# A change to a kernel

A Trainium2 kernel in Tile for eight cores. Each change is traced through the code before it is run; then its result is given, and at the end why.

## The inputs

From the reference program:

~~~python
kernel_name = 'mk_seq_preln_d2_jaxref_r4_a160ed'
~~~

The reference program's inputs, by name, type and shape, before any split over the cores:

~~~text
L0_attn_x: bfloat16 [2, 2048, 256]
L0_attn_Wqkv: bfloat16 [768, 256]
L0_attn_Wproj: bfloat16 [256, 256]
L0_attn_bproj: bfloat16 [256]
L0_ffn_gate_w: bfloat16 [8, 256]
L0_ffn_w1: bfloat16 [8, 256, 256]
L0_ffn_w3: bfloat16 [8, 256, 256]
L0_ffn_w2: bfloat16 [8, 256, 256]
L1_attn_Wq: bfloat16 [256, 256]
L1_attn_Wk: bfloat16 [256, 256]
L1_attn_Wv: bfloat16 [256, 256]
L1_attn_Wo: bfloat16 [256, 256]
L1_ffn_centroid: bfloat16 [8, 256]
L1_ffn_Wg: bfloat16 [8, 256, 684]
L1_ffn_bg: bfloat16 [8, 684]
L1_ffn_W1: bfloat16 [8, 256, 684]
L1_ffn_b1: bfloat16 [8, 684]
L1_ffn_W2: bfloat16 [8, 684, 256]
L1_ffn_b2: bfloat16 [8, 256]
~~~

## The kernel

This version passes the check below. Parts that the changes do not touch are left out, as marked.

~~~python
import math
import ml_dtypes
import numpy as np
from concourse import mybir
BF = mybir.dt.bfloat16
F32 = mybir.dt.float32
U32 = mybir.dt.uint32
AF = mybir.ActivationFunctionType
OP = mybir.AluOpType
AX = mybir.AxisListType
ALL = [list(range(8))]
CORES = ("core_a", "core_b", "hbm")
def input_shard_spec():
    return {
        "L0_attn_x": (None, CORES, None),
        "L0_ffn_w1": (CORES, None, None),
        "L0_ffn_w3": (CORES, None, None),
        "L0_ffn_w2": (CORES, None, None),
        "L1_attn_Wq": (CORES, None),
        "L1_attn_Wk": (CORES, None),
        "L1_attn_Wv": (CORES, None),
        "L1_attn_Wo": (CORES, None),
    }
def _consts():
    r = np.arange(128)
    ident = np.eye(128)
    same = (r[:, None] // 16) == (r[None, :] // 16)
# ... lines 28 to 34 left out
    iota = np.tile(np.arange(8.0)[None, :], (128, 1))
# ... lines 36 to 40 left out
def kernel(tc, ins, outs):
    nc = tc.nc
    V, S, G, T, Y = nc.vector, nc.scalar, nc.gpsimd, nc.tensor, nc.sync
# ... lines 44 to 46 left out
    cf_d = nc.inline_tensor(cf_np, name="cf_table")
    from contextlib import ExitStack
    with ExitStack() as es:
        cp = es.enter_context(tc.sbuf_pool(name="const", bufs=1))
# ... lines 51 to 55 left out
        ET = mybir.EngineType
        es.enter_context(tc.manual_schedule(engines={ET.PE, ET.Activation, ET.DVE, ET.Pool}))
        rot = [0]
        def pm(shape, dt, name):
            rot[0] = (rot[0] + 1) % 3
            return px(shape, dt, name) if rot[0] == 2 else pg(shape, dt, name)
        def pg(shape, dt, name):
            return pp.tile(shape, dt, name=name, tag="gu", bufs=2)
        def px(shape, dt, name):
            return pp.tile(shape, dt, name=name, tag="x", bufs=1)
        def psc(shape, dt, name):
            return pp.tile(shape, dt, name=name, tag="sc", bufs=2)
        xin = l0.tile([128, 4, 256], BF, name="xin")
        Y.dma_start(out=xin[:], in_=ins["L0_attn_x"].rearrange("b (i p) d -> p (b i) d", p=128))
        cb = cp.tile([128, 264], BF, name="cb")
        S.dma_start(out=cb[:], in_=cb_d[:, :])
        rows = l0.tile([1, 256], BF, name="rows")
        S.dma_start(out=rows[:], in_=ins["L0_attn_bproj"][:].rearrange("(o d) -> o d", o=1))
        wl = l0.tile([128, 3, 2, 256], BF, name="wl")
        wqkv = l0.tile([128, 6, 256], BF, name="wqkv", tag="wqkv")
        cf = cp.tile([128, cf_np.shape[1]], F32, name="cf")
# ... lines 77 to 81 left out
        wa = l0.tile([128, 256], BF, name="wa")
        for m, nm in enumerate(("Wq", "Wk", "Wv", "Wo")):
            Y.dma_start(out=wa[32 * m:32 * m + 32, :], in_=ins["L1_attn_" + nm][:, :])
        wpr = l0.tile([128, 2, 256], BF, name="wpr")
        Y.dma_start(out=wpr[:], in_=ins["L0_attn_Wproj"].rearrange("(c p) d -> p c d", p=128))
        gc = cp.tile([16, 256], BF, name="gc")
        Y.dma_start(out=gc[0:8, :], in_=ins["L0_ffn_gate_w"][:, :])
        Y.dma_start(out=gc[8:16, :], in_=ins["L1_ffn_centroid"][:, :])
        brow = cp.tile([128, 128], BF, name="brow")
# ... lines 91 to 94 left out
        b2r = cp.tile([8, 256], BF, name="b2r")
# ... lines 96 to 106 left out
        onesb = cp.tile([1, 128], BF, name="onesb")
        V.memset(onesb[:], 1.0)
        vext = l0.tile([128, 4, 2, 129], BF, name="vext")
        V.memset(vext[:, :, :, 128:129], 1.0)
        vmes, kmes, kall, vall = [], [], [], []
        for b in range(2):
            vmes.append(cp.tile([128, 2, 16, 17], BF, name=f"vme{b}"))
            kmes.append([cp.tile([128, 256], BF, name=f"kme0{g}") for g in range(2)] if b == 0 else [cp.tile([128, 512], BF, name="kme1")])
            kall.append([cp.tile([128, 8, 256], BF, name=f"ka0{g}") for g in range(2)] if b == 0 else [cp.tile([128, 8, 512], BF, name="ka1")])
            vall.append(cp.tile([128, 8, 544], BF, name=f"va{b}"))
            V.memset(vmes[b][:, :, :, 16:17], 1.0)
        def keys(b, g):
            return kall[0][g][:] if b == 0 else kall[1][0][:].rearrange("p r (g t) -> p r g t", g=2)[:, :, g]
        wg = cp.tile([128, 2, 43 * 128], BF, name="wg")
        wu = cp.tile([128, 2, 43 * 128], BF, name="wu")
        def load_gu():
            for c in range(2):
                for w, nm in ((wg, "L1_ffn_Wg"), (wu, "L1_ffn_W1")):
                    for h in range(2):
                        Y.dma_start(out=w[:, c, h * 2736:(h + 1) * 2736].rearrange("p (e h) -> p e h", e=4),
                                    in_=ins[nm][4 * h:4 * h + 4, c * 128:(c + 1) * 128, :].rearrange("e p h -> p e h"))
        span = [(684 * e // 128, (684 * e + 683) // 128) for e in range(8)]
        need = [b // 4 for _, b in span]
        last_q = (43 - 1) // 4
        x1 = cp.tile([128, 4, 256], F32, name="x1")
        x2 = cp.tile([128, 4, 256], F32, name="x2")
        neglead, lead1 = cf[:, 181:182], cf[:, 182:183]
        EPS = 1e-6
        def ln(src, n, tag):
            st = sp.tile([128, n, 6], F32, name="st", tag="st" + tag)
            mv = sp.tile([128, n, 2], F32, name="mv", tag="mv" + tag)
            for t in range(n):
                V.bn_stats(st[:, t], src(t))
            for t in range(n):
                V.bn_aggr(mv[:, t], st[:, t])
            rs = sp.tile([128, n], F32, name="rs", tag="rs" + tag)
            ve = sp.tile([128, n], F32, name="ve", tag="ve" + tag)
            V.tensor_scalar(ve[:], mv[:, :, 1], 1e-5, None, op0=OP.add)
            G.tensor_tensor(rs[:], ve[:], eneg[:, :n], op=OP.pow)
            return mv, rs
        def pw(src, n, tag):
            o = sp.tile([128, n], F32, name="pw", tag="pw" + tag)
            G.tensor_tensor(o[:], src, epos[:, :n], op=OP.pow)
            return o
        def top2(lg, tag):
            m8 = sp.tile([128, 8], F32, name="m8", tag="m8" + tag)
            i8 = sp.tile([128, 8], U32, name="i8", tag="i8" + tag)
            f8 = sp.tile([128, 2], F32, name="f8", tag="f8" + tag)
            V.max(m8[:], lg)
            V.max_index(i8[:], m8[:], lg)
            V.tensor_copy(f8[:], i8[:, 0:2])
            return m8, f8
        def weights(dst, f8, th, half):
            w01 = sp.tile([128, 2], F32, name="w01", tag="w01")
            V.tensor_scalar(w01[:, 0:1], th[:], 0.5 * half, 0.5 * half, op0=OP.mult, op1=OP.add)
            V.tensor_scalar(w01[:, 1:2], th[:], -0.5 * half, 0.5 * half, op0=OP.mult, op1=OP.add)
            t1 = sp.tile([128, 8], F32, name="t1", tag="t1")
            t2 = sp.tile([128, 8], F32, name="t2", tag="t2")
            V.tensor_scalar(t1[:], iota8, f8[:, 0:1], w01[:, 0:1], op0=OP.is_equal, op1=OP.mult)
            V.tensor_scalar(t2[:], iota8, f8[:, 1:2], w01[:, 1:2], op0=OP.is_equal, op1=OP.mult)
            V.tensor_add(dst, t1[:], t2[:])
        def bcast(dst, src):
            with tc.collective(replica_groups=ALL, shared_outs=[dst[:]], sems=1) as cc:
                (r0,) = cc.sems
                n = cc.remote_dma_broadcast_einops(dst[:], src, remote_sem=r0, repeat="R p f -> S p R f")
                cc.wait_inc(r0, n, acquire=[dst[:]])
        wqkvT = l0.tile([128, 2, 768], BF, name="wqkvT")
        xnTs = [l0.tile([128, 2, 256], BF, name=f"xnT{b}") for b in range(2)]
        wmA = l0.tile([128, 1024], BF, name="wmA")
        wmB = l0.tile([128, 768], BF, name="wmB")
        wallA = cp.tile([128, 8, 1024], BF, name="wallA", tag="wallA")
        wallB = cp.tile([128, 8, 768], BF, name="wallB", tag="wallB")
        mv, rs = ln(lambda t: xin[:, t], 4, "a")
        tpw = pm([128, 2, 2, 2, 128], BF, "tpw")
        for k in range(2):
# ... lines 182 to 186 left out
        xn = l0.tile([128, 4, 256], BF, name="xn")
# ... lines 188 to 206 left out
        phk = l0.tile([128, 4, 256], BF, name="phk")
        kvss = [l0.tile([128, 2, 17], F32, name=f"kvs{b}") for b in range(2)]
        kvas = [l0.tile([128, 8, 34], F32, name=f"kva{b}") for b in range(2)]
# ... lines 210 to 218 left out
        def q_mm(b):
            qp = (psc if b else pm)([128, 2, 256], F32, "qp")
            qps.append(qp)
            for g in range(2):
                for c in range(2):
                    T.matmul(qp[:, g], wqkvT[:, c, g * 128:(g + 1) * 128], xnTs[b][:, c], start=(c == 0), stop=(c == 1))
        def key_exp(b):
            ek = l0.tile([128, 2, 256], BF, name="ek", bufs=2)
            S.activation(ek[:], kvps[b][:, :, 0:256], AF.Exp)
            S.copy(vext[:, 2 * b:2 * b + 2, :, 0:128], kvps[b][:, :, 256:512].rearrange("p i (g m) -> p i g m", g=2))
            return ek
        def key_min(ek):
            V.tensor_scalar(ek[:], ek[:], 1.0, None, op0=OP.min)
        def key_phi(b, ek):
            V.scalar_tensor_tensor(phk[:, 2 * b:2 * b + 2], kvps[b][:, :, 0:256], 0.0, ek[:], op0=OP.max, op1=OP.add)
        def sums_mm(b):
            kp = pm([128, 2, 129], F32, "kp")
            for g in range(2):
                for i in range(2):
                    T.matmul(kp[:, g], phk[:, 2 * b + i, g * 128:(g + 1) * 128], vext[:, 2 * b + i, g], start=(i == 0), stop=(i == 1))
            return kp
        def sums(b, kp):
            km = l0.tile([128, 2, 8, 16], BF, name="km", bufs=2)
            V.tensor_mul(km[:], kp[:, :, 0:128].rearrange("p g (h m) -> p g h m", h=8), mask8.unsqueeze(1).unsqueeze(3).to_broadcast([128, 2, 8, 16]))
            V.tensor_reduce(kvss[b][:, :, 0:16], km[:].rearrange("p g h m -> p g m h"), axis=AX.X, op=OP.add)
            V.tensor_copy(kvss[b][:, :, 16:17], kp[:, :, 128:129])
            bcast(kvas[b], kvss[b][:].rearrange("p a b -> p (a b)"))
        def q_exp(b):
            eq = l0.tile([128, 2, 256], BF, name="eq", tag=f"eq{b}")
            S.activation(eq[:], qps[b][:], AF.Exp)
            return eq
        def q_phi(b, eq):
            qT = l0.tile([128, 2, 256], BF, name=f"qT{b}")
            qTs.append(qT)
            V.tensor_scalar(eq[:], eq[:], 1.0, None, op0=OP.min)
            V.scalar_tensor_tensor(qT[:], qps[b][:], 0.0, eq[:], op0=OP.max, op1=OP.add)
        def kv_recv(b):
            kvr = l0.tile([128, 2, 17], F32, name="kvr", bufs=2)
            V.tensor_reduce(kvr[:].rearrange("p a b -> p (a b)"), kvas[b][:].rearrange("p r f -> p f r"), axis=AX.X, op=OP.add)
            kvbd = l0.tile([128, 2, 8, 17], BF, name="kvbd", bufs=2)
            V.tensor_mul(kvbd[:], kvr[:].unsqueeze(2).to_broadcast([128, 2, 8, 17]),
                         mask8.unsqueeze(1).unsqueeze(3).to_broadcast([128, 2, 8, 17]))
            kvbds.append(kvbd)
# ... lines 262 to 274 left out
        bb = pm([128, 256], F32, "bb")
        T.matmul(bb[:], onesb[0:1, 0:128], rows[0:1, :], start=True, stop=True)
        bbs = l0.tile([128, 256], BF, name="bbs")
        S.copy(bbs[:], bb[:])
# ... lines 279 to 290 left out
        wprT = l0.tile([128, 2, 256], BF, name="wprT")
# ... lines 292 to 296 left out
        gcT = cp.tile([128, 2, 16], BF, name="gcT")
# ... lines 298 to 301 left out
        def out0(b):
            ops = psc([128, 2, 512], F32, "ops")
            for i in range(2):
                for g in range(2):
                    t = 2 * b + i
                    T.matmul(ops[:, i, g * 136:(g + 1) * 136], qTs[b][:, g, i * 128:(i + 1) * 128], kvbds[b][:, g].rearrange("p h m -> p (h m)"), start=(g == 0), stop=(g == 1), skip_group_check=True)
            yield
            o17 = ops[:, :, 0:272].rearrange("p i (h m) -> p i h m", m=17)
            den = sp.tile([128, 2, 16], F32, name="den")
            V.tensor_scalar(den[:], o17[:, :, :, 16], 1e-6, None, op0=OP.add)
            V.reciprocal(den[:], den[:])
            oa = l0.tile([128, 2, 16, 16], BF, name="oa", bufs=2)
# ... lines 314 to 320 left out
            oT = l0.tile([128, 2, 2, 128], BF, name="oT", bufs=2)
# ... lines 322 to 329 left out
        we0 = cp.tile([128, 4, 8], F32, name="we0")
        x2Ts = {"late": False}
        def moe0_head(b):
            mv, rs = ln(lambda t: x1[:, 2 * b + t], 2, "b")
            yield
            xms = []
            for i in range(2):
                xm = wp.tile([128, 256], BF, name="xm", bufs=2)
# ... lines 338 to 340 left out
            x2T = wp.tile([128, 2, 256], BF, name="x2T", bufs=2)
# ... lines 342 to 348 left out
        def moe0_route(b):
# ... lines 350 to 356 left out
            m8 = sp.tile([128, 2, 8], F32, name="rm8")
            i8 = sp.tile([128, 2, 8], U32, name="ri8")
            f8 = sp.tile([128, 2, 2], F32, name="rf8")
            dif = sp.tile([128, 2], F32, name="rdif")
# ... lines 361 to 367 left out
            th = sp.tile([128, 2], F32, name="rth")
            S.activation(th[:], dif[:], AF.Tanh, scale=0.5)
            yield
            w = sp.tile([128, 2, 2], F32, name="rw")
            V.tensor_scalar(w[:, 0], th[:], 0.5 * half, 0.5 * half, op0=OP.mult, op1=OP.add)
            V.tensor_scalar(w[:, 1], th[:], -0.5 * half, 0.5 * half, op0=OP.mult, op1=OP.add)
            tk = sp.tile([128, 2, 2, 8], F32, name="rtk")
# ... lines 375 to 379 left out
        def moe0_gu(b, e, defer=False):
# ... lines 381 to 386 left out
            sg = l0.tile([128, 2, 256], BF, name="sg", bufs=2)
            S.activation(sg[:], gu[:, 0], AF.Silu)
            def product():
                hh = wp.tile([128, 2, 256], BF, name="hh", bufs=3)
                V.tensor_mul(hh[:], sg[:], gu[:, 1])
                return hh
            return product if defer else product()
        def moe0_dn(b, e, hh, alloc):
            dp = alloc([128, 2, 256], F32, "dp")
            for i in range(2):
                for f in range(2):
                    T.matmul(dp[:, i], hh[:, f, i * 128:(i + 1) * 128], wallB[:, e, f * 256:(f + 1) * 256], start=(f == 0), stop=(f == 1))
            if alloc is not px and (b == 1 or e < 6):
                ys = l0.tile([128, 2, 256], BF, name="ys", bufs=2)
# ... lines 401 to 407 left out
        EARLY = 3
        lk = {"x": None, "g": None}
        def moe0_late(b):
            x2T = x2Ts[b]
            def dn(e, hh):
                lk["x"] = "A"
                dp = px([128, 2, 256], F32, "dp")
                for i in range(2):
                    for f in range(2):
                        T.matmul(dp[:, i], hh[:, f, i * 128:(i + 1) * 128], wallB[:, e, f * 256:(f + 1) * 256], start=(f == 0), stop=(f == 1))
                    yield 262
                lk["x"] = None
                for i in range(2):
                    t = 2 * b + i
                    V.scalar_tensor_tensor(x1[:, t], dp[:, i], we0[:, t, e:e + 1], x1[:, t], op0=OP.mult, op1=OP.add)
            prev = None
            for e in range(EARLY, 8):
                gu = []
                lk["g"] = "A"
                for k in range(2):
                    gp = pg([128, 2, 256], F32, "g0")
                    for f in range(2):
                        for c in range(2):
                            T.matmul(gp[:, f], wallA[:, e, k * 512 + c * 256 + f * 128:k * 512 + c * 256 + f * 128 + 128], x2T[:, c], start=(c == 0), stop=(c == 1))
                        if f == 0:
                            if k == 1:
                                th = wp.tile([128, 2, 256], BF, name="th0", bufs=2)
# ... lines 435 to 437 left out
                    if k == 1:
                        ga = wp.tile([128, 2, 256], BF, name="ga0", bufs=2)
                        V.scalar_tensor_tensor(ga[:], th[:], 1.0, gu[0][:], op0=OP.add, op1=OP.mult)
                        hh = wp.tile([128, 2, 256], BF, name="hh", bufs=3)
                        V.scalar_tensor_tensor(hh[:], ga[:], 0.5, gu[1][:], op0=OP.mult, op1=OP.mult)
                        lk["g"] = None
                    yield 262
                if prev is not None:
                    yield from dn(e - 1, prev)
                prev = hh
            yield
            yield
            yield from dn(7, prev)
            x2Ts["late"] = True
            yield
        waT = cp.tile([128, 2, 4, 256], BF, name="waT")
        qpad = cp.tile([128, 2, 2, 4, 256], BF, name="qpad")
        qss = []
        qwait = [False]
        def prep(b):
            st = sp.tile([128, 2, 6], F32, name="pst")
            mv = sp.tile([128, 2, 2], F32, name="pmv")
            for i in range(2):
                V.bn_stats(st[:, i], x1[:, 2 * b + i])
            for i in range(2):
                V.bn_aggr(mv[:, i], st[:, i])
            rs = sp.tile([128, 2], F32, name="prs")
            V.tensor_scalar(rs[:], mv[:, :, 1], 1e-5, None, op0=OP.add)
# ... lines 466 to 468 left out
            spt = wp.tile([128, 2, 256], F32, name="spt", bufs=1)
            ss = sp.tile([128, 2], F32, name="ss")
            sqj = wp.tile([128, 256], BF, name="sqj", bufs=1)
            for i in range(2):
                V.tensor_scalar(spt[:, i], x1[:, 2 * b + i], mv[:, i, 0:1], rs[:, i:i + 1], op0=OP.subtract, op1=OP.mult)
                V.tensor_scalar(spt[:, i], spt[:, i], -8.0, 8.0, op0=OP.max, op1=OP.min)
                if b == 0:
                    S.activation(sqj[:, 1:256], spt[:, i, 1:256], AF.Square, accum_out=ss[:, i:i + 1])
                else:
                    V.scalar_tensor_tensor(sqj[:, 1:256], spt[:, i, 1:256], 1.0, spt[:, i, 1:256], op0=OP.mult, op1=OP.mult, accum_out=ss[:, i:i + 1])
            yield
            rt3 = sp.tile([128, 3, 2], F32, name="rt3")
# ... lines 481 to 488 left out
            z = sp.tile([128, 2], F32, name="z")
            w_ = sp.tile([128, 2], F32, name="w_")
            V.tensor_scalar(z[:], rt3[:, 0], 1.0 + EPS, None, op0=OP.max)
            V.tensor_add(w_[:], z[:], rt3[:, 1])
            lnw = sp.tile([128, 2], F32, name="lnw")
            d0 = sp.tile([128, 2], F32, name="d0")
            dn = sp.tile([128, 2], F32, name="dn")
# ... lines 496 to 502 left out
            fv = sp.tile([128, 2], F32, name="fv")
            V.scalar_tensor_tensor(fv[:], lnw[:], 0.001, dn[:], op0=OP.max, op1=OP.mult)
            vb = wp.tile([128, 2, 256], BF, name="vb")
# ... lines 506 to 509 left out
            vT = wp.tile([128, 2, 256], BF, name="vT")
# ... lines 511 to 516 left out
            def projmm(which):
                pr = pm([128, 2, 256], F32, "pr")
                for g in range(2):
                    for c in range(2):
                        T.matmul(pr[:, g], waT[:, c, which, g * 128:(g + 1) * 128], vT[:, c], start=(c == 0), stop=(c == 1))
                return pr
            def proj(which, pr=None):
                cl = wp.tile([128, 2, 256], BF, name="cl", bufs=2)
                pr = pr or projmm(which)
                V.tensor_scalar(cl[:], pr[:], lo5, hi5, op0=OP.max, op1=OP.min)
                sq = wp.tile([128, 2, 256], BF, name="sq", bufs=2)
                V.tensor_mul(sq[:], cl[:], cl[:])
                return cl, sq
            def vproj():
                vp = pm([128, 2, 256], F32, "vp")
                for i in range(2):
                    for c in range(2):
                        T.matmul(vp[:, i], vT[:, c, i * 128:(i + 1) * 128], waT[:, c, 2], start=(c == 0), stop=(c == 1))
                return vp
            def vfin(vp, cpy):
                cpy(vmes[b][:, :, :, 0:16], vp[:].rearrange("p i (h m) -> p i h m", h=16))
                bcast(vall[b], vmes[b][:].rearrange("p a b c -> p (a b c)"))
            qs = wp.tile([128, 2, 256], BF, name="qs", bufs=2)
            qss.append(qs)
            if b == 0:
                def mm(dst, which, g):
                    for c in range(2):
                        T.matmul(dst, waT[:, c, which, g * 128:(g + 1) * 128], vT[:, c], start=(c == 0), stop=(c == 1))
                def clip(pr, shape, tags):
                    cl = wp.tile(shape, BF, name="clh", tag=tags[0], bufs=2)
                    V.tensor_scalar(cl[:], pr[:], lo5, hi5, op0=OP.max, op1=OP.min)
                    sq = wp.tile(shape, BF, name="sqh", tag=tags[1], bufs=2)
                    return cl, sq
                def lead(sq, shape, alloc, tag):
                    sm = alloc(shape, F32, "sm")
                    T.matmul(sm[:], bsum, sq[:], start=True, stop=True)
                    x0 = wp.tile(shape, BF, name="x0h", tag=tag, bufs=2)
                    S.activation(x0[:], sm[:], AF.Sqrt, bias=xb1)
                    return x0
                def kfin(g, x0, cl):
                    V.scalar_tensor_tensor(kmes[0][g][:], x0, neglead, cl, op0=OP.mult, op1=OP.add)
                    bcast(kall[0][g], kmes[0][g][:])
                def qfin(g, x0, cl):
                    V.scalar_tensor_tensor(qs[:, g], x0, lead1, cl, op0=OP.mult, op1=OP.add)
                    for p_ in range(4):
                        V.tensor_scalar(qpad[:, 0, g, p_], qs[:, g], par[p_], None, op0=OP.mult)
# ... lines 563 to 584 left out
            xe = wp.tile([128, 2, 2, 8, 16], BF, name="xe", bufs=1)
            V.memset(xe[:], 0.0)
            def roots(sq, sign):
                lk["x"] = "A"
                sm = px([128, 2, 2, 8], F32, "smt")
                for i in range(2):
                    for g in range(2):
                        T.matmul(sm[:, i, g], sq[:, g, i * 128:(i + 1) * 128], hsum, start=True, stop=True)
                yield
                sr = sp.tile([128, 32], F32, name="sr")
# ... lines 595 to 620 left out
            yield
            yield from roots(sqk, -1.0)
            V.tensor_add(kmes[1][0][:].rearrange("p (a b) -> p a b", a=2), roots_out[0][:], clk[:])
            bcast(kall[1][0], kmes[1][0][:])
            qwait[0] = True
            yield
            qwait[0] = False
            yield from roots(sqq, 1.0)
            V.tensor_add(qs[:], roots_out[1][:], clq[:])
            yield
# ... lines 631 to 633 left out
        def drain(it):
            for _ in it:
                pass
        def chain(*its):
            for it in its:
                yield from it
        bcol = cp.tile([128, 2, 43], BF, name="bcol")
        bcolf = cp.tile([128, 2, 43], F32, name="bcolf")
        csqb = cp.tile([128, 8], F32, name="csqb")
        def late_consts():
# ... lines 644 to 652 left out
            csq = sp.tile([16, 1], F32, name="csq")
            cj = wp.tile([16, 256], BF, name="cj")
            V.scalar_tensor_tensor(cj[:], gc[:], 1.0, gc[:], op0=OP.mult, op1=OP.mult, accum_out=csq[:])
            cdg = sp.tile([16, 16], F32, name="cdg")
# ... lines 657 to 659 left out
            cq_p = pm([128, 16], F32, "cq_p")
            T.matmul(cq_p[:], onesf[0:16, :], cdg[:], start=True, stop=True)
            yield
            V.tensor_copy(csqb[:], cq_p[:, 8:16])
            lk["x"] = lk["g"] = None
            yield
        def idle(n):
            for _ in range(n):
                yield
        def wat_copies():
            wat = wallB[:, :, 512:768].rearrange("p r (c m e) -> p c m r e", c=2, m=4)
            for c in range(2):
                for m in range(4):
                    G.tensor_copy(waT[:, c, m].rearrange("p (r e) -> p r e", r=8), wat[:, c, m])
                yield
# ... lines 675 to 697 left out
        for k, _ in enumerate(p0):
# ... lines 699 to 703 left out
            if k in (0, 1, 2):
                f_.append(moe0_gu(1, k, True))
            if k in (2, 3, 6):
                h_.append(f_[len(h_)]())
            if k in (8, 9):
                for e in ((0, 1) if k == 8 else (2,)):
                    moe0_dn(1, e, h_[e], psc if e == 2 else pm)
        e0.close()
        wqs = ExitStack()
        wq = wqs.enter_context(tc.sbuf_pool(name="work1", bufs=2, reuse_waits="tile"))
        wds = {}
        def load_wd():
            for h, es_ in enumerate(((0, 1, 3, 4), (2, 5, 6, 7))):
                n = sum(span[e][1] - span[e][0] + 1 for e in es_)
                wd = cp.tile([128, n, 256], BF, name=f"wd{h}", tag=("wallB", "wallA")[h])
# ... lines 719 to 742 left out
        def gate_gu():
            V.memset(wg[:, :, 5472:5504], 0.0)
            V.memset(wu[:, :, 5472:5504], 0.0)
            for w in (wg, wu):
                for c in range(2):
                    for h in range(2):
                        V.tensor_copy(w[0:1, c, h * 2736:h * 2736 + 1], vall[0][0:1, 0, 0:1])
            load_gu()
        cond = []
        def flag():
            mx = sp.tile([128, 5], F32, name="mx")
            for k, kt in enumerate(kmes[0] + kmes[1]):
                V.tensor_reduce(mx[:, k:k + 1], kt[:], axis=AX.X, op=OP.min)
                yield from idle(1)
            for b in range(2):
                V.tensor_reduce(mx[:, 3 + b:4 + b], qss[b][:].rearrange("p a b -> p (a b)"), axis=AX.X, op=OP.max)
                yield from idle(1)
            m2 = sp.tile([128, 2], F32, name="m2")
            V.tensor_reduce(m2[:, 0:1], mx[:, 0:3], axis=AX.X, op=OP.min)
            V.tensor_reduce(m2[:, 1:2], mx[:, 3:5], axis=AX.X, op=OP.max)
            fl = cp.tile([128, 8, 2], F32, name="fl")
# ... lines 764 to 766 left out
            fm = sp.tile([128, 2], BF, name="fm")
            V.tensor_reduce(fm[:, 0:1], fl[:, :, 0], axis=AX.X, op=OP.min)
            V.tensor_reduce(fm[:, 1:2], fl[:, :, 1], axis=AX.X, op=OP.max)
            yield
# ... lines 771 to 774 left out
            f2_ = sp.tile([1, 2], F32, name="f2_")
            V.tensor_reduce(f2_[:, 0:1], ft[:, 0], axis=AX.X, op=OP.min)
            V.tensor_reduce(f2_[:, 1:2], ft[:, 1], axis=AX.X, op=OP.max)
            V.tensor_scalar(f2_[:, 0:1], f2_[:, 0:1], -1.0, f2_[:, 1:2], op0=OP.mult, op1=OP.mult)
            V.tensor_scalar(f2_[:, 0:1], f2_[:, 0:1], 80.0, None, op0=OP.is_gt)
            bad = cp.tile([1, 1], mybir.dt.int32, name="bad")
# ... lines 781 to 787 left out
        def emit_scores(s):
            blk, g, r, c = steps[s]
            b, i = blk // 2, blk % 2
            kk = keys(b, g)
            sc = psc([128, 2, 4, 128], F32, "scr")
            for j in range(2):
                T.matmul(sc[:, j], kk[64 * j:64 * j + 64, r, c * 128:(c + 1) * 128],
                         qpad[64 * j:64 * j + 64, b, g, :, i * 128:(i + 1) * 128], start=True, stop=True)
            scs[s] = sc
        def emit_exp(s):
            pt = wq.tile([128, 2, 4, 128], BF, name="pt", bufs=3 + 2)
            S.activation(pt[:].rearrange("p a b c -> p (a b c)"), scs.pop(s)[:].rearrange("p a b c -> p (a b c)"), AF.Exp, scale=0.25)
            pts[s] = pt
        def emit_av(s):
            blk, g, r, c = steps[s]
            first = s % 32 == 0
            last = s % 32 == 31
            if first:
                avs[blk] = pp.tile([128, 16, 17], F32, name="av", tag="av", bufs=1)
            av = avs[blk]
            vv = vall[blk // 2][:].rearrange("p r (c h m) -> p r c h m", c=2, h=16)
            pt = pts.pop(s)
            for j in range(2):
                for p_ in range(4):
                    h = 8 * g + 4 * j + p_
                    T.matmul(av[:, h], pt[:, j, p_], vv[:, r, c, h], start=first, stop=(r == 7 and c == 1), skip_group_check=True)
                    first = False
            if last:
                rec = sp.tile([128, 16], F32, name="rec")
                V.reciprocal(rec[:], av[:, :, 16])
                o_sb = wq.tile([128, 16, 16], BF, name="o_sb")
                V.tensor_mul(o_sb[:], av[:, :, 0:16], rec[:].unsqueeze(2).to_broadcast([128, 16, 16]))
                osb[blk] = o_sb
        info = {}
        def pro(t, gap=1, last=False):
            o_sb = osb[t]
            of = o_sb[:].rearrange("p h m -> p (h m)")
            tp = px([128, 2, 128], BF, "tpo2")
            lk["x"] = "P"
            for c in range(2):
                T.transpose(tp[:, c], of[:, c * 128:(c + 1) * 128], ident)
            oT = wq.tile([128, 2, 128], BF, name="oT2", bufs=1)
            V.tensor_copy(oT[:], tp[:])
            yield
            o2 = px([128, 256], F32, "o2")
            lk["x"] = "P"
            for c in range(2):
                T.matmul(o2[:], oT[:, c], waT[:, c, 3], start=(c == 0), stop=(c == 1))
            o2s = wq.tile([128, 256], F32, name="o2s", bufs=1)
            V.tensor_copy(o2s[:], o2[:])
            junk = wq.tile([128, 256], F32, name="junk", bufs=1)
            n2 = sp.tile([128, 1], F32, name="n2")
            V.scalar_tensor_tensor(junk[:, 1:256], o2s[:, 1:256], 1.0, o2s[:, 1:256], op0=OP.mult, op1=OP.mult, accum_out=n2[:])
            V.tensor_scalar(n2[:], n2[:], EPS, 25.0, op0=OP.add, op1=OP.min)
            vn = pw(n2[:], 1, "vn")
            ex = sp.tile([128, 1], F32, name="ex")
            G.tensor_tensor(ex[:], ee[:, 0:1], vn[:], op=OP.pow)
            yield
            yield from idle(gap)
            ri = sp.tile([128, 2], F32, name="ri")
            V.tensor_scalar(ri[:, 1:2], vn[:], 2.0, 2.0 * EPS, op0=OP.mult, op1=OP.add)
            V.reciprocal(ri[:, 1:2], ri[:, 1:2])
            yield
            V.reciprocal(ri[:, 0:1], ex[:])
            sh = sp.tile([128, 1], F32, name="sh")
            V.tensor_scalar(sh[:], ex[:], ri[:, 0:1], ri[:, 1:2], op0=OP.subtract, op1=OP.mult)
            V.tensor_scalar(o2s[:], o2s[:], sh[:], 8.0, op0=OP.mult, op1=OP.min)
            V.tensor_scalar(o2s[:], o2s[:], -8.0, None, op0=OP.max)
            s2 = sp.tile([128, 1], F32, name="s2")
            V.scalar_tensor_tensor(junk[:, 1:256], o2s[:, 1:256], 1.0, o2s[:, 1:256], op0=OP.mult, op1=OP.mult, accum_out=s2[:])
            V.tensor_scalar(s2[:], s2[:], 1.0, EPS, op0=OP.add, op1=OP.add)
            o20 = pw(s2[:], 1, "o20")
            V.tensor_add(x2[:, t, 1:256], o2s[:, 1:256], x1[:, t, 1:256])
            yield
            yield from idle(gap)
            V.tensor_add(x2[:, t, 0:1], o20[:], x1[:, t, 0:1])
            mv, rs = ln(lambda _: x2[:, t], 1, "d")
            yield
            yield from idle(gap)
            xm = wq.tile([128, 256], BF, name="xm2", bufs=1)
            V.tensor_scalar(xm[:], x2[:, t], mv[:, 0, 0:1], rs[:, 0:1], op0=OP.subtract, op1=OP.mult)
            yield
            yield from idle(gap)
            tp = px([128, 2, 128], BF, "tpm2")
            lk["x"] = "P"
            for c in range(2):
                T.transpose(tp[:, c], xm[:, c * 128:(c + 1) * 128], ident)
            x3T = wq.tile([128, 2, 128], BF, name="x3T")
            V.tensor_copy(x3T[:], tp[:])
            x3h = x3T
            if not last:
                x3h = wq.tile([128, 2, 128], BF, name="x3h")
                V.tensor_scalar(x3h[:], tp[:], 0.5, None, op0=OP.mult)
            xf = wq.tile([128, 256], F32, name="xf2", bufs=1)
            V.tensor_scalar(xf[:], x2[:, t], mv[:, 0, 0:1], rs[:, 0:1], op0=OP.subtract, op1=OP.mult)
            xsq = sp.tile([128, 1], F32, name="xsq")
            V.scalar_tensor_tensor(junk[:], xf[:], 1.0, xf[:], op0=OP.mult, op1=OP.mult, accum_out=xsq[:])
            we = sp.tile([128, 8], F32, name="we1")
            info[t] = (x3h, x3T, we, 1.0 if last else 2.0)
            yield
            lp = px([128, 8], F32, "lp2")
            lk["x"] = "P"
            for c in range(2):
                T.matmul(lp[:], x3T[:, c], gcT[:, c, 8:16], start=(c == 0), stop=(c == 1))
            d2 = sp.tile([128, 8], F32, name="d2")
            V.scalar_tensor_tensor(d2[:], lp[:], -2.0, csqb[:], op0=OP.mult, op1=OP.add)
            V.tensor_scalar(d2[:], d2[:], xsq[:], 1e-12, op0=OP.add, op1=OP.max)
            m8, f8 = top2(d2[:], "d")
            ds = pw(m8[:, 0:2], 2, "ds")
            yield
            yield
            dif = sp.tile([128, 1], F32, name="dif2")
            V.tensor_sub(dif[:], ds[:, 0:1], ds[:, 1:2])
            yield
            th = sp.tile([128, 1], F32, name="th")
            S.activation(th[:], dif[:], AF.Tanh, scale=0.5)
            yield
            weights(we[:], f8, th, 1.0)
            web = sp.tile([128, 8], BF, name="web")
            V.tensor_copy(web[:], we[:])
            yield
            wtp = px([8, 128], BF, "wtp")
            lk["x"] = "P"
            T.transpose(wtp[:], web[:], ident)
            weT = sp.tile([8, 128], BF, name="weT")
            V.tensor_copy(weT[:], wtp[:])
            yield
            bp = px([128, 256], F32, "bp")
            lk["x"] = "P"
            T.matmul(bp[:], weT[:], b2r[:], start=True, stop=True)
            V.tensor_add(x2[:, t], bp[:], x2[:, t])
            yield
        def chunks(q):
            return range(4 * q, min(4 * q + 4, 43))
        def gmm(dst, w, q, xT, ks=(0, 1, 2, 3)):
            for k, j in enumerate(chunks(q)):
                if k not in ks:
                    continue
                for c in range(2):
                    T.matmul(dst[:, k], w[:, c, 128 * j:128 * j + 128], xT[:, c], start=(c == 0), stop=(c == 1))
        def pav(shape, dt, name):
            return pp.tile(shape, dt, name=name, tag="av", bufs=1)
        def down_mm(e, st, alloc):
            return [dp for _, dp in down_part(e, st, alloc)][-1]
        def down_part(e, st, alloc):
            dp = alloc([128, 256], F32, "dp1")
            wd, base = wds[e]
            j0, j1 = span[e]
            for j in range(j0, j1 + 1):
                T.matmul(dp[:], st[j // 4][:, j % 4], wd[:, base + j - j0], start=(j == j0), stop=(j == j1))
                if j == j0 + 2:
                    yield 393, dp
            yield 131 * (j1 - j0 - 2), dp
        def down_add(t, e, dp):
            we = info[t][2]
            if e == 7:
                yms[t] = wq.tile([128, 256], BF, name="ym")
            V.scalar_tensor_tensor(yms[t][:] if e == 7 else x2[:, t], dp[:], we[:, e:e + 1], x2[:, t], op0=OP.mult, op1=OP.add)
        yms = {}
        def store(t):
            ym = yms[t]
            ya = wq.tile([128, 8, 256], BF, name="ya", bufs=1)
            bcast(ya, ym[:])
            ob = out[t // 2].rearrange("(r i p) d -> i p r d", r=8, i=2)
            Y.dma_start(out=ob[t % 2], in_=ya[:])
        f2 = "p a b -> p (a b)"
        use_act = [False]
        def moe1(t):
            x3h, x3T, we, _ = info[t]
            raw, st = {}, {}
            def gate(q, mul):
                gb, th, ub = raw.pop(q)
                n = len(chunks(q))
                ga = wq.tile([128, 4, 128], BF, name="ga1")
                V.scalar_tensor_tensor(ga[:, :n].rearrange(f2), th[:, :n].rearrange(f2), 1.0, gb[:, :n].rearrange(f2), op0=OP.add, op1=OP.mult)
                hh = wq.tile([128, 4, 128], BF, name="hh1", bufs=5)
                mul(hh[:, :n], ga[:, :n], ub[:, :n])
                st[q] = hh
            for h in range(2 * last_q + 7):
                q = h // 2
                if q <= last_q:
                    n, j = len(chunks(q)), 4 * q
                if h % 2 == 0 and q - 1 in raw:
                    th = wq.tile([128, 4, 128], BF, name="th1")
                    m = len(chunks(q - 1))
                    S.activation(th[:, :m], raw[q - 1][0][:, :m], AF.Tanh)
                    raw[q - 1][1] = th
                if h % 2 == 0:
                    if use_act[0] and q <= last_q:
                        yield from moe1_tail(t, q, st, lambda: gate(q - 1, V.tensor_mul))
                        return
                    if q <= last_q:
                        while lk["g"] is not None:
                            yield
                        lk["g"] = "M"
                        gp = pg([128, 4, 128], F32, "gp1")
                        gmm(gp, wg, q, x3h, (0, 1))
                        yield 264
                        gmm(gp, wg, q, x3h, (2, 3))
                        gb = wq.tile([128, 4, 128], BF, name="gb1")
                        lk["g"] = None
                        V.tensor_add(gb[:, :n], gp[:, :n], bcol[:, 0, j:j + n].unsqueeze(2).to_broadcast([128, n, 128]))
                        yield 132 * (n - 2)
                elif q <= last_q:
                    while lk["g"] is not None:
                        yield
                    lk["g"] = "M"
                    up = pg([128, 4, 128], F32, "up1")
                    gmm(up, wu, q, x3T, (0, 1))
                    yield 264
                    gmm(up, wu, q, x3T, (2, 3))
                    ub = wq.tile([128, 4, 128], BF, name="ub1")
                    lk["g"] = None
                    V.tensor_add(ub[:, :n], up[:, :n], bcol[:, 1, j:j + n].unsqueeze(2).to_broadcast([128, n, 128]))
                    raw[q] = [gb, None, ub]
                    yield 132 * (n - 2)
                if h % 2 and 1 <= q <= last_q + 1:
                    gate(q - 1, G.tensor_mul)
                if q > last_q:
                    yield 270
                for e in range(8):
                    if 2 * need[e] + 6 == h:
                        while lk["x"] is not None:
                            yield
                        lk["x"] = "M"
                        for c, dp in down_part(e, st, px):
                            yield c
                        down_add(t, e, dp)
                        lk["x"] = None
            yield
            store(t)
            yield
        rot3 = [0]
        swap = [False]
        entered = [False]
        full = [0]
        held, adds = [], []
        def flush(keep=0):
            while adds:
                down_add(*adds.pop(0))
            while len(held) > keep:
                st, p_, u_, sgs, tag = held.pop(0)
                if not isinstance(sgs, list):
                    n = len(chunks(p_))
                    hh = wq.tile([128, 4, 128], BF, name="hh4", tag=tag[0], bufs=tag[1])
                    V.tensor_mul(hh[:, :n], sgs[:, :n], u_[:, :n])
                    st[p_] = hh
                    continue
                hh = wq.tile([128, 4, 128], BF, name="hh2", bufs=6)
                for k, j in enumerate(chunks(p_)):
                    V.scalar_tensor_tensor(hh[:, k], u_[:, k], bcolf[:, 1, j:j + 1], sgs[k][:], op0=OP.add, op1=OP.mult)
                st[p_] = hh
        def moe1_tail(t, q0=0, st=None, before=None):
            x3h, x3T, we, gs = info[t]
            entered[0] = True
            st = {} if st is None else st
            rest_of = q0 > 0
            todo = [e for e in range(8) if 2 * need[e] + 6 >= 2 * q0]
            for q in range(q0, last_q + (4 if rest_of else 3)):
                nxt = None
                if q == q0 + 1 and before:
                    before()
                if q <= last_q:
                    rot3[0] += 1
                    if rot3[0] % 3 == 0:
                        g_, u_ = pg([128, 4, 128], F32, "gt1")[:], pg([128, 4, 128], F32, "ut1")[:]
                    else:
                        gu = psc([128, 2, 4, 128], F32, "gu1")
                        g_, u_ = gu[:, 0], gu[:, 1]
                    gmm(g_, wg, q, x3h)
                    gmm(u_, wu, q, x3T)
                    flush(1)
                    if (rest_of and not full[0] & 2) or (not rest_of and q % 2):
                        sg = wq.tile([128, 4, 128], BF, name="sg4", tag="th1")
                        ub = wq.tile([128, 4, 128], BF, name="ub4", tag="ub1")
                        for k, j in enumerate(chunks(q)):
                            S.activation(sg[:, k], g_[:, k], AF.Silu, bias=bcolf[:, 0, j:j + 1], scale=gs)
                        for k, j in enumerate(chunks(q)):
                            S.activation(ub[:, k], u_[:, k], AF.Identity, bias=bcolf[:, 1, j:j + 1])
                        nxt = (st, q, ub, sg, ("hh1", 5) if rest_of else ("hh2", 6))
                    sgs = []
                    for k, j in enumerate(chunks(q) if nxt is None else ()):
                        sg = wq.tile([128, 128], BF, name="sg1", tag=("th1", "gb1", "ub1", "ga1")[k])
                        S.activation(sg[:], g_[:, k], AF.Silu, bias=bcolf[:, 0, j:j + 1], scale=gs)
                        sgs.append(sg)
                    nxt = nxt or (st, q, u_, sgs, None)
                flush(0 if nxt is None or not rest_of else 1)
                if nxt:
                    held.append(nxt)
                while not full[0] & 1 and todo and need[todo[0]] + (3 if rest_of else 2) <= q:
                    while len(adds) > (1 if full[0] & 4 else 0):
                        down_add(*adds.pop(0))
                    e = todo.pop(0)
                    swap[0] = not swap[0]
                    adds.append((t, e, down_mm(e, st, px if swap[0] and full[0] & 4 else pav)))
                yield
            flush()
            store(t)
            yield
        N = len(steps)
        sideA = chain(moe0_late(1), prep(1), flag())
        sideB = chain(load_wd(), late_consts())
        pros, moes = [], []
        ended = set()
        def step_(key, it):
            try:
                return next(it)
            except StopIteration:
                ended.add(key)
        def free(me, banks="xg"):
            return all(lk[k] in (None, me) for k in banks)
        def advance(key, it, credit, must=""):
            while credit > 0 or any(lk[k] == key for k in must):
                c = step_(key, it)
                if c is None:
                    break
                credit -= c
            return credit
        def all_moes():
            for t in range(3):
                while t not in info:
                    yield
                yield
                yield from moe1(t)
        rest = all_moes()
        ca = cm = 0
        emit_scores(0)
        for s in range(N):
            if s + 1 < N:
                emit_scores(s + 1)
            emit_exp(s)
            if lk["x"] == "P":
                lk["x"] = None
            if s == 4:
                gate_gu()
            if s >= 2 and not (qwait[0] and s < 48):
                if free("A"):
                    ca = advance("A", sideA, min(ca, 0) + 650)
            if s >= 20 and x2Ts["late"] and free("B"):
                step_("B", sideB)
            if s >= 32 and s % 32 == 3 + 1:
                t = s // 32 - 1
                pros.append((t, pro(t)))
            for t, p in pros:
                if t not in ended and free("P", "x"):
                    step_(t, p)
            busy = any(t not in ended for t, _ in pros)
            cm = advance("M", rest, min(cm, 0) + (500 if s < 80 else 620), "xg")
            if s >= 3:
                emit_av(s - 3)
        for s in range(N - 3, N):
            emit_av(s)
        use_act[0] = True
        lk["x"] = None
        full[0] = 1
        while not entered[0]:
            next(rest)
        p = pro(3, 0, True)
        next(p)
        npro = 1
        full[0] = 0
        while 3 not in info:
            next(p)
            npro += 1
            if npro <= 5:
                full[0] = 3 if npro == 5 else 0
                next(rest, None)
        full[0] = 2
        next(p)
        pace = [3, 1, 1, 0, 1]
        for q, _ in enumerate(moe1_tail(3)):
            if q < 5:
                next(rest, None)
            for _ in range(pace[q] if q < 5 else 1):
                if step_(3, p) is None and 3 in ended:
                    full[0] |= 4
            next(rest, None)
        drain(p)
        drain(rest)
        drain(sideA)
        wqs.close()
        def exact(t):
            b, i = t // 2, t % 2
            mx = wq.tile([128, 16, 4], F32, name="mxs")
            mq = wq.tile([128, 16], BF, name="mq")
            for h in range(16):
                g, j, p_ = h // 8, h % 8 // 4, h % 4
                for u in range(4):
                    sm = psc([128, 2, 256], F32, "smx")
                    T.matmul(sm[:], qpad[64 * j:64 * j + 64, b, g, p_, i * 128:(i + 1) * 128], keys(b, g)[64 * j:64 * j + 64, 2 * u:2 * u + 2, :], start=True, stop=True)
                    V.tensor_reduce(mx[:, h, u:u + 1], sm[:].rearrange("p a b -> p (a b)"), axis=AX.X, op=OP.max)
            V.tensor_reduce(mq[:], mx[:], axis=AX.X, op=OP.max)
            tp = px([16, 128], BF, "tpmq")
            T.transpose(tp[:], mq[:], ident)
            nm = wq.tile([16, 16, 128], BF, name="nm")
            V.tensor_mul(nm[:], tp[:].unsqueeze(1).to_broadcast([16, 16, 128]), id16.unsqueeze(2).to_broadcast([16, 16, 128]))
            mb = wq.tile([128, 16, 128], BF, name="mb")
            for u in range(4):
                mp = pg([128, 4, 128], F32, "mp")
                T.matmul(mp[:], on16[:], nm[:, 4 * u:4 * u + 4], start=True, stop=True)
                V.tensor_copy(mb[:, 4 * u:4 * u + 4], mp[:])
            for s in range(32 * t, 32 * t + 32):
                emit_scores(s)
                sc, g = scs[s], steps[s][1]
                V.tensor_sub(sc[:].rearrange("p j q t -> p (j q) t"), sc[:].rearrange("p j q t -> p (j q) t"), mb[:, 8 * g:8 * g + 8])
                emit_exp(s)
                emit_av(s)
            drain(pro(t, 1, True))
            drain(moe1_tail(t))
        with tc.If(cond[0] != 0):
            with tc.sbuf_pool(name="work2", bufs=1) as wq:
                on16 = wq.tile([16, 128], BF, name="on16")
                V.memset(on16[:], 1.0)
                info.clear()
                for t in range(4):
                    exact(t)
~~~

## The check

Each version is built for the chip and then run in the instruction-level simulator with its race detector on. The run must end, and the outputs must be finite and agree with the reference within bounds. A version can fail by a data race, a semaphore race, a deadlock, NaN or inf, wrong values, a read of memory that it has not written, or a refusal by the build. The simulator fills memory that was never written with NaN and refuses most reads of bytes that still belong to an earlier tile. Tile gives a tile its slot at its first write; tiles of one tag take their slots in the order in which the code first writes them, while other ready work may be reordered; a deadlock over slots is found when the kernel is built. The race detector takes semaphore waits and drains, with what follows from them, as order. Queue order serves between TensorE's matmuls and transposes, except in the row-tile case below; on another engine it does not order a compute instruction's write after an earlier compute instruction's read, whatever the distance. It also counts as data races, when nothing orders them, two engines on one PSUM bank and 32-partition quadrant, reads included; two matmuls from different row tiles of one tiling mode into one bank and quadrant; and two Pool instructions in which different Q7 cores both read or both write the same 16 partitions, the cores being counted from each operand's start partition. A wait on an engine's compute instruction covers its earlier compute instructions. Most reads of SBUF or PSUM bytes last written under another tensor's name are refused, padding included.

## Change 1, to the kernel above

~~~diff
--- before.py
+++ after.py
@@ -960,7 +960,7 @@
                 n = len(chunks(q))
                 ga = wq.tile([128, 4, 128], BF, name="ga1")
                 V.scalar_tensor_tensor(ga[:, :n].rearrange(f2), th[:, :n].rearrange(f2), 1.0, gb[:, :n].rearrange(f2), op0=OP.add, op1=OP.mult)
-                hh = wq.tile([128, 4, 128], BF, name="hh1", bufs=5)
+                hh = wq.tile([128, 4, 128], BF, name="hh1", bufs=6)
                 mul(hh[:, :n], ga[:, :n], ub[:, :n])
                 st[q] = hh
             for h in range(2 * last_q + 7):
@@ -974,7 +974,7 @@
                     raw[q - 1][1] = th
                 if h % 2 == 0:
                     if use_act[0] and q <= last_q:
-                        yield from moe1_tail(t, q, st, lambda: gate(q - 1, V.tensor_mul))
+                        yield from moe1_tail(t, q, st, lambda: [gate(k, V.tensor_mul) for k in list(raw)], True)
                         return
                     if q <= last_q:
                         while lk["g"] is not None:
@@ -1003,8 +1003,6 @@
                     yield 132 * (n - 2)
                 if h % 2 and 1 <= q <= last_q + 1:
                     gate(q - 1, G.tensor_mul)
-                if q > last_q:
-                    yield 270
                 for e in range(8):
                     if 2 * need[e] + 6 == h:
                         while lk["x"] is not None:
@@ -1014,7 +1012,7 @@
                             yield c
                         down_add(t, e, dp)
                         lk["x"] = None
-            yield
+                yield
             store(t)
             yield
         rot3 = [0]
@@ -1033,15 +1031,14 @@
                     V.tensor_mul(hh[:, :n], sgs[:, :n], u_[:, :n])
                     st[p_] = hh
                     continue
-                hh = wq.tile([128, 4, 128], BF, name="hh2", bufs=6)
+                hh = wq.tile([128, 4, 128], BF, name="hh2", tag=tag[0], bufs=tag[1])
                 for k, j in enumerate(chunks(p_)):
                     V.scalar_tensor_tensor(hh[:, k], u_[:, k], bcolf[:, 1, j:j + 1], sgs[k][:], op0=OP.add, op1=OP.mult)
                 st[p_] = hh
-        def moe1_tail(t, q0=0, st=None, before=None):
+        def moe1_tail(t, q0=0, st=None, before=None, rest_of=False):
             x3h, x3T, we, gs = info[t]
             entered[0] = True
             st = {} if st is None else st
-            rest_of = q0 > 0
             todo = [e for e in range(8) if 2 * need[e] + 6 >= 2 * q0]
             for q in range(q0, last_q + (4 if rest_of else 3)):
                 nxt = None
@@ -1064,13 +1061,13 @@
                             S.activation(sg[:, k], g_[:, k], AF.Silu, bias=bcolf[:, 0, j:j + 1], scale=gs)
                         for k, j in enumerate(chunks(q)):
                             S.activation(ub[:, k], u_[:, k], AF.Identity, bias=bcolf[:, 1, j:j + 1])
-                        nxt = (st, q, ub, sg, ("hh1", 5) if rest_of else ("hh2", 6))
+                        nxt = (st, q, ub, sg, ("hh1", 6) if rest_of else ("hh2", 6))
                     sgs = []
                     for k, j in enumerate(chunks(q) if nxt is None else ()):
                         sg = wq.tile([128, 128], BF, name="sg1", tag=("th1", "gb1", "ub1", "ga1")[k])
                         S.activation(sg[:], g_[:, k], AF.Silu, bias=bcolf[:, 0, j:j + 1], scale=gs)
                         sgs.append(sg)
-                    nxt = nxt or (st, q, u_, sgs, None)
+                    nxt = nxt or (st, q, u_, sgs, ("hh1", 6) if rest_of else ("hh2", 6))
                 flush(0 if nxt is None or not rest_of else 1)
                 if nxt:
                     held.append(nxt)
@@ -1131,8 +1128,8 @@
             for t, p in pros:
                 if t not in ended and free("P", "x"):
                     step_(t, p)
-            busy = any(t not in ended for t, _ in pros)
-            cm = advance("M", rest, min(cm, 0) + (500 if s < 80 else 620), "xg")
+            if s % (8 if s < 64 else 4):
+                advance("M", rest, 1e9)
             if s >= 3:
                 emit_av(s - 3)
         for s in range(N - 3, N):
~~~

### Trace

1. Diff, in order:
 - `gate`: tag `hh1` goes from 5 to 6 slots of [128,4,128] BF, 1024 bytes per partition each.
 - `moe1`'s handover to the tail: `before` now gates every key of `raw`, and a fifth argument `True` is passed.
 - `yield 270` is removed; the bare `yield` moves inside the `h` loop.
 - `flush`: the `hh2` write takes its tag and depth from `held`.
 - `moe1_tail`: `rest_of` becomes a parameter.
 - `held` tuples: `("hh1", 6)` or `("hh2", 6)`, also on the PSUM branch.
 - Main loop: credit pacing of `rest` becomes one `advance("M", rest, 1e9)` wherever `s % 8` (`s < 64`) or `s % 4` is nonzero.

2. Does credit 1e9 run away, or stop holding a lock? `advance` breaks when `c is None`. The bare yields are the one ending each `h`, the lock waits, and those in `all_moes`. Between `lk["g"] = "M"` and its `None` there is only `yield 264`; between `lk["x"] = "M"` and its `None` only `yield c`. So M always stops with both locks free, and the missing `must="xg"` has nothing left to guard. `busy` and `cm` have no later reader.

3. Where is `rest` at s = 127? An unblocked pro(0) starts at s = 36 and sets `info[0]` on its 11th step, s = 46. Advances from 46 to 127: 16 before 64 and 48 after, 64 in all. One `moe1` costs 1 + 27 + 1 = 29 (`last_q` = 10, 27 values of `h`). Two cost 58, so about six remain and moe1(2) stands near h = 4; lock waits can put it at h = 0 or in the end of moe1(1).

4. Can `moe1_tail` be entered with t = 1? pro(3)'s `x3T` would then need the slot of `x3T` of t = 1 while later matmuls still read it. That needs moe1(1) at h ≤ 21. Reaching h = 22 needs 29 + 1 + 22 = 52 advances, so there are 12 to spare. M waits on `x` only at its downs, h = 8, 10, 14, 16, 18, 22, 24, 26 (`need` = 1,2,4,5,6,8,9,10). A pro takes x in six steps, and only those meeting a down cost an advance. Delay from A is partly hidden in `roots` and `flag`. The margin looks sufficient. With moe1(1) at h ≥ 22, `q <= last_q` is false, it runs to its store, and moe1(2) enters at h = 0.

5. Does q0 = 0 work? `rest_of = q0 > 0` would have been false and `gate(-1)` would have found no key. Now `True` is passed, and `list(raw)` is empty. For q0 = 2, h = 3 left q = 1 in `raw` after gating q = 0; h = 4 writes `th1` and sets `raw[1][1]` before the tail. `before` runs at q = 3 with all three operands written. `list(raw)` is a copy, so `pop` does not disturb it. Closed.

6. Are downs lost or repeated? `moe1` did those with 2*need+6 < 2*q0; `todo` takes the rest. The tail runs to q = 13, and need[7] + 3 = 13. Closed.

7. Does a down now read `we` too early? Pro steps write `we` at step 16, s = 51 unblocked; first down h = 8. M takes h0 at 47, h1 to h7 at 49 to 55, h8 at 57. The earlier 500 credit against 528 per `h` was a little faster, so the new pace adds slack. For t = 1, info comes at s = 78 and the first down past 90. Closed on the printed lines.

8. Can `hh1` deadlock? The PSUM branch for t = 2 now also writes it. In steady tail, iteration q sees hh up to q-2 and downs need ≤ q-3; a down spans at most three indices, so at most four are live. The hard point is the skip. After entry (full = 1), npro 2, 3, 4 run with full = 0 and npro 5 runs q0+4 with full = 3, no downs. Then moe1_tail(3) q = 0 flushes all of `held`, writing q0+3 and q0+4. With Q = q0+5, written is Q-1; the oldest pending down has need = Q-4 and may read Q-6. Six live tiles, Q-6 to Q-1, exactly six slots. Iteration Q then writes no further `hh1` before its downs: `held` has only t = 3's entry and `flush(1)` keeps it. The next new `hh1` follows those downs in program order. Five slots would not have sufficed; six do.

9. The entry skip: at q0+1 `before` writes q0-1 while need = q0-3 is pending, oldest q0-5. Five live, within six.

10. `hh2` in `work1` now serves only t = 3, with the same six slots and fewer writers. Shapes and dtype are equal across both tags.

11. PSUM of held entries: `rot3` cycles sc, sc, gu. With `held` = [a, b], the third gmm takes the third place, and `flush(1)` drains a before the new `sg1` tiles; two slots per `th1`/`gb1`/`ub1`/`ga1` suffice. `raw`'s tiles from q0-1 hold one slot until q0+1, and q0 uses the other. Closed.

12. Does a smaller q0 leave `rest` unfinished? From q0 = 0 the tail has 14 iterations; 5 are before moe1_tail(3), and its loop offers 10 in the first five trips. `drain(rest)` closes the remainder.

13. x3T slots: x3T(2), near s = 110, replaces x3T(0), whose last gmm was emitted before about s = 80. x3T(3) replaces x3T(1), finished by step 4. Closed.

14. Engines and operands: no instruction changes engine except `V.tensor_mul` in `before`, already DVE. The Trainium skill states that DVE and ScalarE may read PSUM, so held PSUM operands are legal. Growth is 1 KiB per partition; the pool total cannot be formed here.

15. Forecast: no fault was found. The riskiest access is the `hh1` write for q0+4 during tail(3)'s flushes at q = 0, closed by `bufs=6` and the downs of iteration Q; the remaining doubt is the step 4 margin.

Verdict before the run: it passes the check (chance of passing: 79 in 100).

### Result

The version passed the check.

## Why change 1 passed

A near version deadlocked:

~~~text
concourse.bass_interp.DeadlockException: Deadlock detected!
Tile dp1_4490 (needed by I-4491, InstMatmult from kernel.py::937) is waiting for a slot of tag 'av' of pool 'ps' (bufs=1); all of that tag's slots are held by dp1_4480.
Tile hh2_4476 (needed by I-4477, InstTensorScalarPtr from kernel.py::1036) is waiting for a slot of tag 'hh2' (without tag= or offset=, a tile's tag is its name) of pool 'work1' (bufs=6); all of that tag's slots are held by hh2_4262, hh2_4364, hh2_4377, hh2_4432, hh2_4461, hh4_4328.
If the tiles on a line above must be live at the same time, raise bufs= for their tag or give some of them another tag.
[cut]
~~~

From that version to this one:

~~~diff
--- before.py
+++ after.py
@@ -961,5 +961,5 @@
                 ga = wq.tile([128, 4, 128], BF, name="ga1")
                 V.scalar_tensor_tensor(ga[:, :n].rearrange(f2), th[:, :n].rearrange(f2), 1.0, gb[:, :n].rearrange(f2), op0=OP.add, op1=OP.mult)
-                hh = wq.tile([128, 4, 128], BF, name="hh1", bufs=5)
+                hh = wq.tile([128, 4, 128], BF, name="hh1", bufs=6)
                 mul(hh[:, :n], ga[:, :n], ub[:, :n])
                 st[q] = hh
@@ -1032,5 +1032,5 @@
                     st[p_] = hh
                     continue
-                hh = wq.tile([128, 4, 128], BF, name="hh2", bufs=6)
+                hh = wq.tile([128, 4, 128], BF, name="hh2", tag=tag[0], bufs=tag[1])
                 for k, j in enumerate(chunks(p_)):
                     V.scalar_tensor_tensor(hh[:, k], u_[:, k], bcolf[:, 1, j:j + 1], sgs[k][:], op0=OP.add, op1=OP.mult)
@@ -1062,5 +1062,5 @@
                         for k, j in enumerate(chunks(q)):
                             S.activation(ub[:, k], u_[:, k], AF.Identity, bias=bcolf[:, 1, j:j + 1])
-                        nxt = (st, q, ub, sg, ("hh1", 5) if rest_of else ("hh2", 6))
+                        nxt = (st, q, ub, sg, ("hh1", 6) if rest_of else ("hh2", 6))
                     sgs = []
                     for k, j in enumerate(chunks(q) if nxt is None else ()):
@@ -1068,5 +1068,5 @@
                         S.activation(sg[:], g_[:, k], AF.Silu, bias=bcolf[:, 0, j:j + 1], scale=gs)
                         sgs.append(sg)
-                    nxt = nxt or (st, q, u_, sgs, None)
+                    nxt = nxt or (st, q, u_, sgs, ("hh1", 6) if rest_of else ("hh2", 6))
                 flush(0 if nxt is None or not rest_of else 1)
                 if nxt:
~~~

In the deadlocked version every product of the PSUM branch in `flush`, where `sgs` is a list, took a slot of `hh2` (`bufs=6`). The message shows `hh2_4476` waiting while six earlier tiles hold all six slots, one of them `hh4_4328`. The only printed source of an `hh4` under that tag is the `("hh2", 6)` tuple, which only a tail with `rest_of` false appends. A handed-over tail takes the PSUM branch whenever `full[0] & 2` is set, as it is while moe1_tail(3) runs. So products of moe1_tail(3) and of the handed-over tail shared the tag. `dp1_4490` waits for the single `av` slot, held by `dp1_4480`, so the downs that would free products could not proceed. The whole cycle is cut from the message.

The passing version gives the PSUM branch its tail's own tag, `tag=tag[0], bufs=tag[1]`: `("hh1", 6)` for a handed-over tail, `("hh2", 6)` for moe1_tail(3). Neither tail's product then waits for a slot that the other tail's downs must free.

The tightest place left is `hh1` after `full[0] = 3` has suppressed the downs of iteration q0+4: once the flushes of moe1_tail(3) at q = 0 have written products up to q0+4, the oldest pending down, with `need` q0+1, may read q0-1. That makes at most six, the depth written. The deciding rule, from the check and the message: tiles of one tag take slots in the order written, and a wait that closes a circle is refused at build.

On a chip. No chip run of this version is shown, and a pass in the simulator leaves that open.

The trace in hindsight. The forecast was right. Step 8 decided it, with step 10: at most six live `hh1` tiles in six slots, and `hh2` in `work1` left to t = 3. One statement is false and one goes too far. Step 2 lists the bare yields as "the one ending each `h`, the lock waits, and those in `all_moes`"; the `yield` after `store(t)` is another. Step 3 does count it: "One `moe1` costs 1 + 27 + 1 = 29" is the `yield` in `all_moes`, the 27 values of `h` and the `yield` after `store(t)`. Step 7's "h1 to h7 at 49 to 55" fits the seven advances. Step 13's "x3T(2), near s = 110" is the 11th step of a pro begun at s = 100, which is s = 110 when unblocked. The pass settles the step 4 doubt and the slot counts for this build only.

To carry over. When two interleaved generators write products under one tag, count for each the oldest tile a postponed reader still needs against `bufs`, and check whether one generator's writes wait on the other's reads.
